# A change to a kernel

A Trainium2 kernel in raw Bass for eight cores. Each change is traced through the code before it is run; then its result is given, and at the end why.

## The inputs

From the reference program:

~~~python
kernel_name = 'mk_conv_attn_hybrid_d2_conv_nchw256_r2_8dfcd2'
~~~

The reference program's inputs, by name, type and shape, before any split over the cores:

~~~text
x: float32 [16, 128, 32, 32]
L0_conv_key_v_input_reduction: float32 [16, 128, 32, 32]
L0_conv_Wq: float32 [256, 128]
L0_conv_gq: float32 [256]
L0_conv_bq: float32 [256]
L0_conv_mq: float32 [256]
L0_conv_vq: float32 [256]
L0_conv_Wkv: float32 [32, 128]
L0_conv_gkv: float32 [32]
L0_conv_bkv: float32 [32]
L0_conv_mkv: float32 [32]
L0_conv_vkv: float32 [32]
L0_conv_Wp: float32 [128, 256]
L0_conv_gp: float32 [128]
L0_conv_bp: float32 [128]
L0_conv_mp: float32 [128]
L0_conv_vp: float32 [128]
L1_attn_ln_a_g: float32 [4, 128]
L1_attn_ln_a_b: float32 [4, 128]
L1_attn_Wq: float32 [4, 128, 256]
L1_attn_Wk: float32 [4, 128, 256]
L1_attn_Wv: float32 [4, 128, 256]
L1_attn_Wg: float32 [4, 128, 24]
L1_attn_Wo: float32 [4, 256, 128]
L1_attn_ln_f_g: float32 [2, 128]
L1_attn_ln_f_b: float32 [2, 128]
L1_attn_W1: float32 [2, 128, 256]
L1_attn_b1: float32 [2, 256]
L1_attn_W2: float32 [2, 256, 128]
L1_attn_b2: float32 [2, 128]
L1_ffn_router_w: float32 [8, 128]
L1_ffn_w1: float32 [8, 128, 128]
L1_ffn_b1: float32 [8, 128]
L1_ffn_w2: float32 [8, 128, 128]
L1_ffn_b2: float32 [8, 128]
~~~

## The kernel

This version passes the check below. Parts that the changes do not touch are left out, as marked.

~~~python
from contextlib import ExitStack
import concourse.bass as bass
import concourse.mybir as mybir
import numpy as np
F32 = mybir.dt.float32
BF16 = mybir.dt.bfloat16
F32R = mybir.dt.float32r
U32 = mybir.dt.uint32
ALU = mybir.AluOpType
ACT = mybir.ActivationFunctionType
AX = mybir.AxisListType
P = 128
CORES = 8
BATCH, C, TOK = 16, 128, 1024
IMAGES = BATCH // CORES
H, DH = 8, 32
# ... lines 17 to 21 left out
HC = P // DH
CH = H // HC
LAYERS, FFNS = 4, 2
FF = 2 * C
EXPERTS = 8
# ... lines 27 to 32 left out
LNG = WO + CH * C
LNB = LNG + 1
# ... lines 35 to 37 left out
FLNG = FB1 + CH
FLNB = FLNG + 1
# ... lines 40 to 52 left out
def build(nc, x, constants, tri, iota8, nsa_w, ffn_w, conv_wq, conv_wp, conv_wkv, conv_bn,
          moe_w1, moe_w2, moe_rw, moe_b1, moe_b2, x1_store, out):
    ctx = ExitStack()
    with ctx:
# ... lines 57 to 67 left out
        identb = sb("identb", [P, P], BF16)
        maskb = sb("maskb", [P, HC * P], BF16)
# ... lines 70 to 132 left out
        def moments(dve, src, tiles, slots, before, measured=stats_ready, ready=moments_ready):
# ... lines 134 to 210 left out
        mw1 = own_flat[:, 0:EXPERTS * C].rearrange("p (e c) -> p e c", e=EXPERTS)
        mw2 = own_flat[:, EXPERTS * C:2 * EXPERTS * C].rearrange("p (e c) -> p e c", e=EXPERTS)
# ... lines 213 to 247 left out
        def loads_and_spills(sp):
            for dst, src in ((bn[:], conv_bn), (const[:], constants[:, 0:2 * P]), (cwq_in, conv_wq.rearrange("(a p) c -> p a c", p=P)),
                             (cwp_in, conv_wp), (cwkv_in, conv_wkv)):
                sp.dma_start(dst, src).then_inc(weights_in, 16)
            sp.dma_start(xins[0], x[0]).then_inc(x_in[0], 16)
            for dst, src in ((mask_in, constants[:, C_MASK:C_MASK + HC * P]), (tri_in, tri), (iota[:], iota8)):
                sp.dma_start(dst, src).then_inc(masks_in, 16)
            sp.dma_start(xins[1], x[1]).then_inc(x_in[1], 16)
            for dst, src in ((w[:], nsa_w[:, 0:2, :]), (f_all[:], ffn_w), (mrw[:], moe_rw), (mb1[:], moe_b1), (mb2[:], moe_b2)):
                sp.dma_start(dst, src).then_inc(layer_weights_in, 16)
            for b in range(IMAGES):
                sp.wait_ge(x1_ready, G * (b + 1))
                sp.dma_start(x1_store[b], x1s[b]).then_inc(x1_spilled, 16)
        def fold_act(act):
            act.wait_ge(weights_in, 16 * FOLD_LOADS)
            nc.scalar.activation(identb[:], ident, ACT.Copy).then_inc(const_ready, 1)
# ... lines 264 to 270 left out
            nc.scalar.activation(maskb[:], mask_in, ACT.Copy)
            nc.scalar.activation(e_top[:], ident[:, 0:1], ACT.Exp, scale=0.0)
            nc.scalar.activation(trib[:], tri_in, ACT.Copy)
            nc.scalar.activation(not_first[:], ident[:, 0:1], ACT.Copy, scale=-1.0, bias=1.0)
# ... lines 275 to 289 left out
        def fold_pe(pe):
# ... lines 291 to 298 left out
            for a in range(CH):
                nc.tensor.matmul(ps[0:BIAS_PARTS, 3, a * P:(a + 1) * P], off_parts[:, :, a], identb[:], start=True, stop=True)
            nc.tensor.matmul(ps[0:BIAS_PARTS, 4, 0:C], off_parts[:, :, 2], identb[:], start=True, stop=True).then_inc(folded_t, 1)
        def fold_variance(dve):
            dve.wait_ge(weights_in, 16 * FOLD_LOADS)
            for lo, n, v in ((0, 2, VQ), (2, 1, VP), (3, 1, VKV)):
                ins = nc.vector.tensor_scalar(bn_var[:, lo:lo + n], bn[:, v:v + n], BN_EPS, None, ALU.add)
# ... lines 306 to 334 left out
        def group_statistics(dve, b):
# ... lines 336 to 342 left out
            nc.vector.scalar_tensor_tensor(gsum[:, 1:2], gmv[:, 0:1], gmv[:, 0:1], gmv[:, 1:2],
                                           ALU.mult, ALU.add).then_inc(gsum_ready, 1)
        def group_variance(dve, b):
# ... lines 346 to 350 left out
            nc.vector.scalar_tensor_tensor(gvar[:], gmom[:, 1:2], LN_EPS, gvar[:], ALU.add,
# ... lines 352 to 359 left out
        def conv_softmax(dve, b):
# ... lines 361 to 376 left out
            for a in range(pairs):
# ... lines 378 to 381 left out
                nc.vector.tensor_reduce(totals, rows, AX.X, ALU.add).then_inc(q_total, 1)
# ... lines 383 to 424 left out
        def convolutions_pool(pool):
# ... lines 426 to 431 left out
            for b in range(IMAGES):
# ... lines 433 to 438 left out
                for g in range(G):
                    some = slice(R * g, R * (g + 1))
                    pool.wait_ge(conv_moments, R * (G * b + g + 1))
                    nc.gpsimd.tensor_scalar(var_both[:, 0, some], mv[:, some, 1], LN_EPS, None, ALU.add)
                    nc.gpsimd.tensor_scalar(var_both[:, 1, some], mv[:, some, 1], 1 + LN_EPS, LN_EPS ** 2, ALU.mult,
                                            ALU.add).then_inc(conv_veps, 1)
# ... lines 445 to 512 left out
        def convolutions_act(act):
            fold_act(act)
            for b in range(IMAGES):
                for a in range(2):
                    act.wait_ge(kv_ps, 2 * b + a + 1)
                    nc.scalar.activation(kv_c[:, a * BANK:(a + 1) * BANK], ps[0:2 * DH, a, :], ACT.Identity,
                                         bias=bn_off[0:2 * DH, 3:4], scale=bn_inv[0:2 * DH, 3:4]).then_inc(kv_ready, 1)
                act.wait_ge(kmax_ready, b + 1)
                nc.scalar.activation(kv_c[0:DH, :], kv_c[0:DH, :], ACT.Exp, bias=kmax[:, 0:1]).then_inc(kexp_ready, 1)
# ... lines 522 to 555 left out
        own_ready = sem("own_ready")
# ... lines 557 to 595 left out
        experts_loaded = sem("experts_loaded")
# ... lines 597 to 623 left out
        up = big_a
# ... lines 625 to 636 left out
        SEGS = LAYERS * IMAGES * G
        PER = R * CH
        UNITS = SEGS * PER
        TILES = SEGS * R
# ... lines 641 to 657 left out
        def fht_side(seg):
            return (seg + 1) % G if seg + 1 < SEGS else seg % G
# ... lines 660 to 670 left out
        for k in range(SEGS):
            nxt = PER * (k + 1)
            last = k == SEGS - 1
            places = [(UNITS, LAST_TAIL + n) for n in range(len(TAIL))] if last else [(nxt + n, place) for n, place in TAIL]
# ... lines 675 to 685 left out
        for k in range(1, SEGS):
# ... lines 687 to 690 left out
        for s in range(UNITS + 1):
            now, parts = s < UNITS, range(unit(s)[1] + 1)
# ... lines 693 to 696 left out
        for n in range(len(TAIL)):
            X_ORDER = X_ORDER + jobs_at(UNITS, LAST_TAIL + n)
        X_USE = {key: n for n, key in enumerate(X_ORDER)}
        X_BANK = [XBANK + n % XBANKS if n < STEADY else XBANK + 2 + n % 2 for n in range(len(X_ORDER))]
        def used_before(n, bank):
            return max([m for m in range(n) if X_BANK[m] == bank], default=None)
        X_AFTER = [used_before(n, bank) for n, bank in enumerate(X_BANK)]
        LAST_KV = [max([(name, k, r) for name in ("qk", "vg") for r in range(R)], key=X_USE.get) for k in range(SEGS)]
# ... lines 705 to 727 left out
        CHUNKS_BEFORE = [sum(unit(v)[1] + 1 for v in range(u)) for u in range(UNITS + 1)]
# ... lines 729 to 734 left out
        WEIGHTED = [sum(weight_steps(m) for m in range(n)) for n in range(TILES + 1)]
        def terms_count(tile):
            return R + tile % R + 2 + (tile % R == 0)
        TERMED = [sum(2 + (m % R == 0) for m in range(n)) for n in range(TILES + 1)]
# ... lines 739 to 741 left out
        for k in range(SEGS):
            g = k % G
            slot = 0
            for r in OWN_ORDER:
                t, n = R * g + max(r, 0), max(r, 0) + 1
                q = q_tok[:, t, :].rearrange("p (h d) -> p h d", h=H).unsqueeze(1).broadcast_to([P, n, H, DH])
                if r == BEFORE:
                    keys, dst = kv_prev[:, g, 0, :].rearrange("p (h d) -> p h d", h=H).unsqueeze(1), lw[:, t, :, 0].unsqueeze(1)
                else:
                    keys, dst = kv[:, g, 0:n, 0, :].rearrange("p j (h d) -> p j h d", h=H), lg[:, t, :, 0:n].rearrange("p h j -> p j h")
                OWN_JOBS.append((r, n, slot, q, keys, dst))
                slot += n
        OWN_STEPS = R + 1
        def previous_loads(segs):
            return segs + segs // G
        NORMS = [("head", k) for k in range(G, GROUPS)]
        for k in range(SEGS):
            if has_ffn(k):
                NORMS.append(("ffn", k))
            if k + GROUPS < SEGS:
                NORMS.append(("head", k + GROUPS))
        FFN_NORMS = [k for what, k in NORMS if what == "ffn"]
        HEAD_NORMS = list(range(G, SEGS))
        UPDATES = [key for key in X_ORDER if key[0] in ("wo", "ff2")]
        UPDATES_PER_TAIL = 2
        def slots_of(seg):
            first = R * (seg % GROUPS)
# ... lines 769 to 776 stand in the diff
                  ("up", 1, 1), ("add", 0, 6), ("add", 0, 7), ("share", 1), ("gelu", 1, 1)]
        for m in range(1, GROUPS):
            more = m + 1 < GROUPS
            meanwhile = {0: [("bias", m)], 1: [("out", m - 1)]}
            if more:
                meanwhile[0] = meanwhile[0] + [("rows", m + 1)]
                meanwhile.update({2: [("norm", m + 1)], 3: [("channels", m + 1)], 4: [("logits", m + 1)], 5: [("route", m + 1)],
                                6: [("share", m + 1)]})
            for e in range(EXPERTS):
                FINISH += [("down", m, e)] + meanwhile.get(e, []) + [("add", m, e)]
                coming = (m, e + 2) if e + 2 < EXPERTS else (m + 1, e + 2 - EXPERTS)
                if coming[0] < GROUPS:
                    FINISH += [("up", *coming), ("gelu", *coming)]
        FINISH.append(("out", GROUPS - 1))
        ROWS_BANK, LOGITS_BANK, DOWN_BANK = KBANK, KBANK + 1, XBANK
        def group(g):
            return slice(R * g, R * (g + 1))
        CHANNEL_BANKS = (1,) + (ROWS_BANK,) * (GROUPS - 1)
        OUT_BANK = XBANK + 2
        def last_tail(n):
            return jobs_at(UNITS, LAST_TAIL + n)
        def hidden(seg):
            first = R * (seg % GROUPS)
            return xa[:, first:first + R, :].rearrange("p t c -> p (t c)")
        def by_gpsimd(u):
            return u // CH < TILES - 1
        def values_times_weights(engine, u):
            seg, g, r, a, t = unit(u)
            return engine.tensor_tensor(
                terms[:, u // CH % 2, a * P:(a + 1) * P, 0:R].rearrange("p (h d) j -> p h j d", h=HC),
                v_sel[:, u % VSLOTS, :].rearrange("p (h j d) -> p h j d", h=HC, j=R),
                pt[:, t, a * HC:(a + 1) * HC, R:2 * R].unsqueeze(3).broadcast_to([P, HC, R, DH]), ALU.mult)
# ... lines 809 to 815 stand in the diff
        def kv_whole(seg, a):
            return kv[:, seg % G, :, :, a * P:(a + 1) * P].rearrange("p j k (h d) -> p h (j k) d", h=HC)
        def kv_half(seg, part, a):
            return kv_part[:, seg % G, part, a * HC:(a + 1) * HC, :].rearrange("p h (x d) -> p h x d", d=DH)
        def low_part(eng, engine, seg, a, ready):
            eng.wait_ge(high_ready, CH * seg + a + 1)
            engine.tensor_tensor(kv_half(seg, 1, a), kv_whole(seg, a), kv_half(seg, 0, a).bitcast(F32),
                                 ALU.subtract).then_inc(ready, 1)
        def layers():
            with nc.Block() as block:
                @block.sync
                def _(sp):
                    loads_and_spills(sp)
                    def next_weights(i):
                        filled(sp, ("wo", GROUPS * i + GROUPS - 1, 0))
                        sp.dma_start(w[:, i % 2], nsa_w[:, (i + 2) % LAYERS, :]).then_inc(w_loaded, 16)
                        sp.wait_ge(w_loaded, 16 * (i + 1))
                    for k in range(SEGS):
                        g = k % G
                        evacuated(sp, max([("qk", k, R - 1), ("vg", k, R - 1)], key=X_USE.get))
                        sp.dma_start(kv_prev[1:P, g], kv[0:P - 1, g, R - 1]).then_inc(prev_in, 16)
                        if g:
                            sp.dma_start(kv_prev[0:1, g], kv[P - 1:P, g - 1, R - 1]).then_inc(prev_in, 16)
                        sp.wait_ge(prev_in, 16 * previous_loads(k + 1))
                        if k % GROUPS == 1 and 1 <= k // GROUPS < LAYERS - 1:
                            next_weights(k // GROUPS - 1)
                    sp.wait_ge(own_ready, OWN_STEPS * SEGS)
                    sp.dma_start(mw1, moe_w1.rearrange("e d f -> d e f")).then_inc(experts_loaded, 16)
                    sp.dma_start(mw2, moe_w2.rearrange("e f d -> f e d")).then_inc(experts_loaded, 16)
                    sp.wait_ge(x1_spilled, 16 * IMAGES)
                    for b in range(IMAGES):
                        sp.wait_ge(kdot_ready, UNITS - PER * (IMAGES - 1 - b))
                        if b:
                            sp.wait_ge(x1_back, 16 * b)
                        sp.dma_start(x2[:, T * b:T * (b + 1)], x1_store[b]).then_inc(x1_back, 16)
                    sp.wait_ge(experts_loaded, 32)
                    sp.wait_ge(x1_back, 16 * IMAGES)
                    for m in range(GROUPS):
                        b, g = divmod(m, G)
                        sp.wait_ge(outt_ready, m + 1)
                        sp.dma_start(out[b, :, g * BANK:(g + 1) * BANK], out_c[:, m * BANK:(m + 1) * BANK]).then_inc(out_stored, 16)
                @block.scalar
                def _(act):
                    def out(key, dst, src, func, last=True, **kw):
                        ins = nc.scalar.activation(dst, src, func, **kw)
                        if last:
                            ins.then_inc(act_out, 1)
                    def evacuate(key):
                        name, seg, n = key
                        g, cur = seg % G, weights_of(seg)
                        if name in DVE_KEYS:
                            return
                        bank = x_bank(key)
                        filled(act, key)
                        if name == "ht":
                            if seg % GROUPS == 0 and layer_of(seg) >= 2:
                                act.wait_ge(w_loaded, 16 * (layer_of(seg) - 1))
                            out(key, columns(g), bank.rearrange("c (r n) -> c r n", r=R), ACT.Identity,
                                bias=cur[:, LNB:LNB + 1], scale=cur[:, LNG:LNG + 1])
                        elif name == "fht":
                            f = f_all[:, ffn_of(seg)]
                            out(key, columns(fht_side(seg)), bank.rearrange("c (r n) -> c r n", r=R), ACT.Identity,
                                bias=f[:, FLNB:FLNB + 1], scale=f[:, FLNG:FLNG + 1])
                        elif name == "qt":
                            out(key, qT[:, n, g * BANK:(g + 1) * BANK], bank, ACT.Copy, scale=SCALE)
                        elif name == "kc":
                            if seg >= 2 * G:
                                act.wait_ge(s_ready, PER * (seg - g - G))
                            out(key, k_mean[:, seg // G % 2, :, g * P:(g + 1) * P], bank[:, 0:CH * P].rearrange("p (a n) -> p a n", a=CH),
                                ACT.Copy, scale=1.0 / R)
                        elif name == "vc":
                            out(key, vc[:, g * HD:(g + 1) * HD], bank[:, 0:HD], ACT.Copy, scale=1.0 / R)
                        elif name == "qk":
                            if seg >= G:
                                act.wait_ge(o_ready, R * (seg - 1))
                            out(key, q_tok[:, R * g + n, :], bank[:, 0:HD], ACT.Copy, last=False)
                            out(key, kv[:, g, n, 0, :], bank[:, HD:2 * HD], ACT.Copy)
                        elif name == "vg":
                            out(key, kv[:, g, n, 1, :], bank[:, 0:HD], ACT.Copy, last=False)
                            out(key, gates[:, R * g + n].rearrange("p a h -> p (a h)"), bank[:, HD:HD + 3 * H], ACT.Exp, scale=-1.0)
                        elif name == "ot":
                            out(key, oT[:, n, :], bank, ACT.Copy)
                        elif name == "ff1":
                            out(key, z_buf[:, n, :], bank, ACT.Identity, bias=f_all[:, ffn_of(seg), FB1 + n:FB1 + n + 1])
# ... lines 900 to 908 left out
                    def exponentials(s):
# ... lines 910 to 912 left out
                        for h in range(HC):
                            nc.scalar.activation(e_tok[:, s % 2, h, 0:n], score(s, h), ACT.Exp,
                                                 bias=max_of(s)[:, h:h + 1],
# ... lines 916 to 924 left out
                    for s in range(UNITS + 2):
                        seg, g, r, a, t = unit(s)
                        now = s < UNITS
                        q = s % PER
                        evacuate_all(s, 0)
                        if s % CH == 0 and 0 < s <= UNITS:
# ... lines 931 to 945 left out
                        if s + 1 < UNITS:
# ... lines 947 to 965 left out
                        if 1 <= s <= UNITS:
# ... lines 967 to 977 left out
                    for step, *of in FINISH:
# ... lines 979 to 981 left out
                        if step == "tail":
                            evacuate_all(UNITS, LAST_TAIL + of[0])
# ... lines 984 to 990 left out
                        elif step == "gelu":
# ... lines 992 to 996 left out
                            nc.scalar.activation(up[:, e % 2, columns_g], ps[:, k % 2, :], ACT.Gelu,
                                                 bias=mb1[:, e:e + 1]).then_inc(up_ready, 1)
# ... lines 999 to 1003 left out
                def _(pe):
# ... lines 1005 to 1009 left out
                    def project(key):
                        name, seg, n = key
                        g, cur = seg % G, weights_of(seg)
                        bank = free(key)
                        if name in ("ht", "fht"):
                            if name == "fht":
                                pe.wait_ge(normed, R * (FFN_NORMS.index(seg) + 1))
                            elif seg >= G:
                                pe.wait_ge(head_normed, R * (HEAD_NORMS.index(seg) + 1))
                            rows = hn[:, R * g:R * (g + 1)] if name == "fht" or seg < G else hn_head
                            for r in range(R):
                                last = nc.tensor.transpose(bank[:, r * P:(r + 1) * P], rows[:, r, :], ident)
                        elif name == "qt":
                            evacuated(pe, ("ht", seg, 0))
                            if seg % GROUPS == 0 and layer_of(seg) >= 2:
                                pe.wait_ge(w_loaded, 16 * (layer_of(seg) - 1))
                            last = nc.tensor.matmul(bank, cur[:, WQ + n * P:WQ + (n + 1) * P], columns(g), start=True, stop=True)
                        elif name == "kc":
                            pe.wait_ge(hm_ready, seg + 1)
                            for a in range(CH):
                                last = nc.tensor.matmul(bank[:, a * P:(a + 1) * P], cur[:, WK + a * P:WK + (a + 1) * P],
                                                        h_mean[:, g * P:(g + 1) * P], start=True, stop=True)
                        elif name == "vc":
                            last = nc.tensor.matmul(bank[:, 0:HD], h_mean[:, g * P:(g + 1) * P], cur[:, WV:WV + HD],
                                                    start=True, stop=True)
                        elif name == "qk":
                            t = R * g + n
                            evacuated(pe, ("qt", seg, 1))
                            for a in range(CH):
                                nc.tensor.transpose(bank[:, a * P:(a + 1) * P], qT[:, a, t * P:(t + 1) * P], ident)
                            last = nc.tensor.matmul(bank[:, HD:2 * HD], hT[:, tile_columns(t)], cur[:, WK:WK + HD], start=True, stop=True)
                        elif name == "vg":
# ... lines 1042 to 1049 stand in the diff
                        elif name == "wo":
                            evacuated(pe, ("ot", seg, CH - 1))
                            for r in range(R):
                                for a in range(CH):
                                    last = nc.tensor.matmul(bank[:, r * C:(r + 1) * C], oT[:, a, r * P:(r + 1) * P],
                                                            cur[:, WO + a * C:WO + (a + 1) * C], start=(a == 0), stop=(a == CH - 1))
                        elif name == "ff1":
                            evacuated(pe, ("fht", seg, 0))
                            last = nc.tensor.matmul(bank, f_all[:, ffn_of(seg), F1 + n * P:F1 + (n + 1) * P], columns(fht_side(seg)),
                                                    start=True, stop=True)
                        elif name == "ff2":
                            pe.wait_ge(leaky_ready, CH * (FFN_SEGS.index(seg) + 1))
                            for r in range(R):
                                for a in range(CH):
                                    last = nc.tensor.matmul(bank[:, r * C:(r + 1) * C], z_buf[:, a, r * P:(r + 1) * P],
                                                            f_all[:, ffn_of(seg), F2 + a * C:F2 + (a + 1) * C],
                                                            start=(a == 0), stop=(a == CH - 1))
                        last.then_inc(x_full, 1)
# ... lines 1068 to 1076 stand in the diff
                            if r == 0:
                                evacuated(pe, ("qt", seg, a))
                                evacuated(pe, ("kc", seg, 0))
                            if u:
                                pe.wait_ge(exp_ready, HC * u)
                        else:
                            pe.wait_ge(first_pair, u + 1)
                        n = (g + 1) * P
                        for h in range(2 * pair, 2 * pair + 2):
                            rows = slice(h * DH, (h + 1) * DH)
                            last = nc.tensor.matmul(score(u, h), qT[rows, a, t * P:(t + 1) * P], k_mean[rows, seg // G % 2, a, 0:n],
                                                    start=pair == 0, stop=False)
                        if pair == 0:
                            last.then_inc(first_pair, 1)
                        else:
                            for b in range(2):
                                masked = ps[:, b, :].rearrange("p (k x) -> p k x", k=PAIRS)[:, :, g * P:n]
                                last = nc.tensor.matmul(masked, identb[:], maskb[:, 0:PAIRS * P].rearrange("p (k x) -> p k x", k=PAIRS),
                                                        start=False, stop=True)
                            last.then_inc(s_ready, 1)
                    def score_pairs(u):
                        for pair in range(PAIRS):
                            score_pair(u, pair)
                    def gather(u):
                        seg, g, r, a, t = unit(u)
                        evacuated(pe, ("hot", u, g))
# ... lines 1103 to 1133 left out
                    for s in range(UNITS + 1):
                        seg, g, r, a, t = unit(s)
                        now = s < UNITS
                        ahead = s + 1 < UNITS
# ... lines 1138 to 1179 left out
                    for step, *of in FINISH:
                        m = of[0] if of else 0
                        g = m % G
                        if step == "tail":
                            project_all(UNITS, LAST_TAIL + of[0])
                        elif step == "channels":
                            pe.wait_ge(row_normed, R * (m + 1))
                            if m == 0:
                                pe.wait_ge(exp_ready, HC * UNITS)
# ... lines 1189 to 1193 left out
                        elif step == "logits":
# ... lines 1195 to 1197 left out
                            else:
                                pe.wait_ge(kdot_ready, UNITS)
                                pe.wait_ge(v_out, UNITS)
# ... lines 1201 to 1209 left out
                        elif step == "bias":
# ... lines 1211 to 1217 left out
                        elif step == "up":
                            e = of[1]
                            k = EXPERTS * m + e
                            if k == 0:
                                pe.wait_ge(experts_loaded, 32)
# ... lines 1223 to 1226 left out
                            nc.tensor.matmul(ps[:, k % 2, :], mw1[:, e, :], columns(g), start=True, stop=True).then_inc(up_ps, 1)
                        elif step == "down":
# ... lines 1229 to 1231 left out
                            if k == 0:
                                for bank in (DOWN_BANK, DOWN_BANK + 1):
                                    read_out(pe, X_ORDER[used_before(len(X_ORDER), bank)])
                            if k >= 2:
                                pe.wait_ge(down_used, R * (k - 1))
                            for r in range(R):
                                lo = g * BANK + r * P
                                last = nc.tensor.matmul(ps[:, DOWN_BANK + k % 2, r * C:(r + 1) * C], up[:, e % 2, lo:lo + P], mw2[:, e, :],
# ... lines 1240 to 1251 left out
                def _(pool):
                    def own_products(seg, jobs):
                        for k in [OWN_STEPS * seg + job for job in jobs]:
                            r, n, slot, q, keys, dst = OWN_JOBS[k]
                            if seg:
                                pool.wait_ge(own_ready, k - OWN_STEPS + 1)
# ... lines 1258 to 1265 left out
                    def norm(what, seg):
# ... lines 1267 to 1270 left out
                        nc.gpsimd.tensor_scalar(veps[:, some], mv[:, some, 1], LN_EPS, None, ALU.add).then_inc(veps_ready, 1)
# ... lines 1272 to 1283 left out
                    def ffn_offset(seg):
                        rows = xa[:, slots_of(seg)[0]:slots_of(seg)[-1] + 1, :]
                        pool.wait_ge(normed, R * (FFN_NORMS.index(seg) + 1))
                        nc.gpsimd.tensor_tensor(rows, rows, f_all[:, ffn_of(seg), FB2:FB2 + C].unsqueeze(1).broadcast_to([P, R, C]),
                                                ALU.add).then_inc(offset_ready, 1)
# ... lines 1289 to 1302 left out
                    def chained(sem, count, ins):
                        ins.then_inc(sem, 1)
                        pool.wait_ge(sem, count)
                    def open_gates(seg):
# ... lines 1307 to 1309 left out
                        nc.gpsimd.tensor_scalar(some, some, 1.0, None, ALU.add).then_inc(gates_ready, 1)
# ... lines 1311 to 1334 left out
                    def own_block_total(seg):
# ... lines 1336 to 1340 left out
                        chained(total_step, 2 * seg + 2, nc.gpsimd.tensor_tensor(total, total, own_exp[:, g, 0], ALU.add))
# ... lines 1342 to 1354 left out
                    def weights(tile):
# ... lines 1356 to 1365 left out
                        if r == R - 1:
# ... lines 1367 to 1371 left out
                            chained(weight_step, step + 2, nc.gpsimd.tensor_tensor(
                                pt[:, t, :, 0:R], pt[:, t, :, 0:R], own_w[:].unsqueeze(2).broadcast_to([P, H, R]), ALU.add))
# ... lines 1374 to 1379 left out
                        if r:
                            last = nc.gpsimd.tensor_tensor(pt[:, t, :, r - 1:r + 1], pt[:, t, :, r - 1:r + 1], pw[:, t], ALU.add)
                        else:
                            last = nc.gpsimd.tensor_tensor(pt[:, t, :, 0], pt[:, t, :, 0], pw[:, t, :, 1], ALU.add)
# ... lines 1384 to 1399 left out
                            nc.gpsimd.tensor_tensor(
                                buf[:, :, n].rearrange("p (h d) -> p h d", h=H),
                                kv_prev[:, g, 1, :].rearrange("p (h d) -> p h d", h=H),
                                pw[:, t, :, 0].unsqueeze(2).broadcast_to([P, H, DH]), ALU.mult).then_inc(term_ready, 1)
                            n += 1
                        blocks_term(tile, n)
                    def row_norm(m):
                        pool.wait_ge(row_moments, R * (m + 1))
                        nc.gpsimd.tensor_scalar(veps[:, group(m)], mv[:, group(m), 1], LN_EPS, None, ALU.add).then_inc(row_veps, 1)
                        pool.wait_ge(row_veps, m + 1)
                        nc.gpsimd.tensor_tensor(rstd[:, group(m)], veps[:, group(m)], minus_half[:, group(m)], ALU.pow).then_inc(row_rstd, 1)
                    convolutions_pool(pool)
                    pool.wait_ge(layer_weights_in, 16 * LATE_LOADS)
                    pool.wait_ge(const_ready, CONST_READY)
                    own_products(0, range(3))
                    open_gates(0)
                    window_less(0, 0)
                    selection_less(0)
                    for tile in range(TILES):
                        seg, r = divmod(tile, R)
                        ahead = seg + 1 < SEGS
                        if r < 2:
                            own_products(seg, [3 + r])
                        if r == R - 1:
                            if ahead:
                                own_products(seg + 1, range(3))
# ... lines 1426 to 1432 stand in the diff
                            window_less(seg, 1)
                            own_arguments(seg)
                        if r == R - 1 and ahead:
                            open_gates(seg + 1)
                            window_less(seg + 1, 0)
                        if tile + 1 < TILES:
                            selection_less(tile + 1)
                        if tile == 0:
                            for k in range(G, GROUPS):
                                norm("head", k)
                        if r == 0 and seg:
                            if has_ffn(seg - 1):
                                norm("ffn", seg - 1)
                                ffn_norm(seg - 1)
                                ffn_offset(seg - 1)
                            elif seg - 1 + GROUPS < SEGS:
                                norm("head", seg - 1 + GROUPS)
                        if r == R - 1:
                            if seg and has_ffn(seg - 1) and seg - 1 + GROUPS < SEGS:
                                norm("head", seg - 1 + GROUPS)
                            if seg + G < SEGS:
                                head_norm(seg + G)
                    def gap_exponential(m):
                        some = group(m % G)
                        pool.wait_ge(gap_ready, m + 1)
                        nc.gpsimd.tensor_tensor(gap[:, some], euler[:, some], gap[:, some], ALU.pow).then_inc(gap_exp, 1)
                    for step, *of in FINISH:
                        if step == "route":
                            gap_exponential(of[0])
                        elif step == "norm_ffn":
                            norm("ffn", SEGS - 1)
                            ffn_norm(SEGS - 1)
                            ffn_offset(SEGS - 1)
# ... lines 1466 to 1468 left out
                def _(dve):
# ... lines 1470 to 1475 left out
                    def block_mean(seg):
                        evacuated(dve, ("ht", seg, 0))
                        g = seg % G
                        nc.vector.tensor_reduce(h_mean[:, g * P:(g + 1) * P],
                                                hT[:].rearrange("c (r n) -> c n r", r=R)[:, g * P:(g + 1) * P, :],
                                                AX.X, ALU.add).then_inc(hm_ready, 1)
                    def largest(u):
                        if u < UNITS:
                            dve.wait_ge(s_ready, u + 1)
                            nc.vector.tensor_reduce(max_of(u).rearrange("p (k b) -> p k b", k=PAIRS), scores(u), AX.X, ALU.max, negate=True).then_inc(negmax_ready, 1)
# ... lines 1486 to 1499 left out
                    def selected_scores(u):
                        seg, g, r, a, t = unit(u)
                        dve.wait_ge(kdot_ready, u + 1)
                        nc.vector.tensor_reduce(lg[:, t, a * HC:(a + 1) * HC, R:2 * R], prod[:, u % 2], AX.X, ALU.add).then_inc(sel_ready, 1)
# ... lines 1504 to 1506 left out
                    def hide_first(tile):
                        seg, g, r, t = local(tile)
                        dve.wait_ge(sel_ready, CH * (tile + 1))
                        if g == 0:
                            nc.vector.tensor_scalar(lg[:, t, :, R:2 * R], lg[:, t, :, R:2 * R], first_mask[:, 0:1], None,
                                                    ALU.add).then_inc(masked_ready, 1)
                    def selection_max(tile):
# ... lines 1514 to 1516 left out
                        dve.wait_ge(own_ready, OWN_STEPS * seg + OWN_ORDER.index(r) + 1)
# ... lines 1518 to 1520 left out
                    def selection_sum(tile):
                        dve.wait_ge(sel_exp, tile + 1)
                        nc.vector.tensor_reduce(sums[:, local(tile)[3], 1, :], ex[:, tile % 2], AX.X, ALU.add).then_inc(sel_sum, 1)
                    def selected_values(u):
                        dve.wait_ge(weight_step, WEIGHTED[TILES])
# ... lines 1526 to 1531 left out
                    def add_terms(tile):
# ... lines 1533 to 1540 left out
                        nc.vector.tensor_reduce(o_tok[:, r, :], terms[:, tile % 2, :, 0:terms_count(tile)],
                                                AX.X, ALU.add).then_inc(o_ready, 1)
                    def own_scores(seg, jobs):
                        for k in [OWN_STEPS * seg + job for job in jobs]:
                            _, n, slot, _, _, dst = OWN_JOBS[k]
                            dve.wait_ge(own_mul, k + 1)
                            nc.vector.tensor_reduce(dst, own_prod[:, slot:slot + n].rearrange("p j (h d) -> p j h d", h=H),
                                                    AX.X, ALU.add).then_inc(own_ready, 1)
                    def own_block_score(seg):
                        g = seg % G
                        dve.wait_ge(own_ready, OWN_STEPS * (seg + 1))
                        nc.vector.tensor_reduce(neg_last[:, g, 0], lg[:, R * g + R - 1, :, 0:R], AX.X, ALU.add).then_inc(mean_step, 1)
# ... lines 1553 to 1559 left out
                    def window_max(seg, half):
                        g = seg % G
                        dve.wait_ge(own_ready, OWN_STEPS * seg + (3 if half == 0 else OWN_STEPS))
                        for r in (2 * half, 2 * half + 1):
                            t = R * g + r
                            if r == 0:
                                before = seg + (seg + 1) // G
                                nc.vector.tensor_reduce(lw[:, t, :, 1], own_prod[:, 0].rearrange("p (h d) -> p h d", h=H), AX.X,
                                                        ALU.add).then_inc(win_first, 1)
                                if g == 0:
                                    nc.vector.tensor_scalar(lw[:, t, :, 0], lw[:, t, :, 0], first_mask[:, 0:1], None,
                                                            ALU.add).then_inc(win_first, 1)
# ... lines 1572 to 1574 left out
                    def window_sum(seg, half):
                        lo = R * (seg % G) + 2 * half
                        dve.wait_ge(win_exp, 2 * seg + half + 1)
                        nc.vector.tensor_reduce(sums[:, lo:lo + 2, 2, :], lw[:, lo:lo + 2], AX.X, ALU.add).then_inc(win_sum, 1)
                    def add_to_residual(key):
# ... lines 1580 to 1583 left out
                        nc.vector.tensor_tensor(hidden(seg), x_bank(key), hidden(seg), ALU.add).then_inc(xa_ready, 1)
# ... lines 1585 to 1588 left out
                    def leaky(seg):
# ... lines 1590 to 1593 left out
                    def expert_rows(m):
                        some = group(m)
                        dve.wait_ge(x1_back, 16 * (m // G + 1))
                        dve.wait_ge(xa_ready, UPDATES.index(("ff2", SEGS - GROUPS + m, 0)) + 1)
                        link(nc.vector.tensor_tensor(x2[:, some], x2[:, some], xa[:, some], ALU.add))
                        for t in slots_of(m):
                            nc.vector.bn_stats(stats[:, t, :], x2[:, t, :]).then_inc(row_stats, 1)
                        for t in slots_of(m):
                            dve.wait_ge(row_stats, t + 1)
                            nc.vector.bn_aggr(mv[:, t, :], stats[:, t, :]).then_inc(row_moments, 1)
                    def expert_norm(m):
# ... lines 1605 to 1611 left out
                        link(nc.vector.tensor_tensor(x2[:, group(m)], x2[:, group(m)], hn2[:, group(m % G)], ALU.add))
                    def route(m):
# ... lines 1614 to 1632 left out
                        dve.wait_ge(gap_exp, m + 1)
                        link(nc.vector.tensor_scalar(share0[:, some], gap[:, some], 1.0, None, ALU.add))
                        link(nc.vector.reciprocal(share0[:, some], share0[:, some]))
                        link(nc.vector.tensor_tensor(share1[:, some], gap[:, some], share0[:, some], ALU.mult))
                        for part, pick in ((share0, pick0), (share1, pick1)):
                            ins = nc.vector.tensor_tensor(pick[:, some], pick[:, some],
                                                          part[:, some].unsqueeze(2).broadcast_to([P, R, EXPERTS]), ALU.mult)
                        link(ins)
                        nc.vector.tensor_tensor(share[:, some], pick0[:, some], pick1[:, some], ALU.add).then_inc(share_ready, 1)
                        dve.wait_ge(share_ready, m + 1)
                    convolutions_dve(dve)
                    dve.wait_ge(const_ready, CONST_READY)
                    x1_moments(dve, IMAGES - 1, 0)
                    x1_rows(dve, IMAGES - 1, 0)
                    x1_moments(dve, IMAGES - 1, 1)
                    block_mean(0)
                    x1_rows(dve, IMAGES - 1, 1)
                    dve.wait_ge(conv_normed, CONV_ROWS[1])
                    largest(0)
                    for k in range(G, GROUPS):
                        moments(dve, xa, slots_of(k), slots_of(k), R * NORMS.index(("head", k)))
                    for s in range(UNITS + 4):
                        now = s < UNITS
                        seg, q = s // PER, s % PER
                        tail = seg - 1 if now and seg >= 1 else None
                        ahead = seg + 1 if now and seg + 1 < SEGS else None
# ... lines 1659 to 1668 stand in the diff
                        if s % CH and s >= 5:
                            add_terms((s - 5) // CH)
                        if q == 5 and ahead is not None:
                            block_mean(ahead)
                        if q == 7 and ffn:
                            leaky(tail)
                        if now:
                            if WHOLE_UNITS[seg % G] <= q < WHOLE_UNITS[seg % G] + CH:
                                low_part(dve, nc.vector, seg, q - WHOLE_UNITS[seg % G], low_ready)
                            if q == 2:
                                own_scores(seg, range(3))
                                window_max(seg, 0)
                            if q == 4:
                                own_scores(seg, [3])
                            if q == 6:
                                own_scores(seg, [4])
                                own_block_score(seg)
                                window_max(seg, 1)
                        if tail is not None:
                            if q == 4:
                                add_to_residual(("wo", tail, 0))
                        if s % CH and 3 <= s <= UNITS + 1:
                            tile = (s - 3) // CH
                            if tile % CH == 0:
                                window_sum(tile // R, tile % R // 2)
                            selection_sum(tile)
                        if 1 <= s <= UNITS:
                            selected_products(s - 1)
                            selected_scores(s - 1)
                        if s % CH and 3 <= s <= UNITS + 1:
                            reciprocals((s - 3) // CH)
                        if s % CH == 0 and 2 <= s <= UNITS:
# ... lines 1701 to 1709 stand in the diff
                        m = of[0] if of else 0
                        if step == "tail":
                            for key in last_tail(of[0]):
                                if key in UPDATES:
                                    add_to_residual(key)
                        elif step == "leaky":
                            leaky(SEGS - 1)
                        elif step == "rows":
                            expert_rows(m)
                        elif step == "norm":
                            expert_norm(m)
                        elif step == "route":
                            route(m)
                        elif step == "bias":
                            dve.wait_ge(b2_ps, m + 1)
                            rows = x2[:, group(m)].rearrange("p t c -> p (t c)")
                            nc.vector.tensor_tensor(rows, ps[:, LOGITS_BANK, :], rows, ALU.add).then_inc(acc_ready, 1)
                        elif step == "add":
                            e = of[1]
                            k = EXPERTS * m + e
                            dve.wait_ge(down_ps, k + 1)
                            dve.wait_ge(acc_ready, m + 1)
                            for r in range(R):
                                t, at = R * (m % G) + r, R * m + r
                                if e:
                                    dve.wait_ge(down_used, R * (k - 1) + r + 1)
                                nc.vector.scalar_tensor_tensor(x2[:, at, :], ps[:, DOWN_BANK + k % 2, r * C:(r + 1) * C], share[:, t, e:e + 1],
                                                               x2[:, at, :], ALU.mult, ALU.add).then_inc(down_used, 1)
            fresh()
        layers()
        with nc.Block() as block:
            @block.sync
            def _(sp):
                sp.wait_ge(out_stored, 16 * IMAGES * G)
# ... lines 1744 to 1755 left out
def kernel(**inputs):
# ... lines 1757 to 1782 left out
    shared = {
# ... lines 1784 to 1787 left out
        "moe_w1": mo("w1"), "moe_w2": mo("w2"), "moe_rw": mo("router_w").T,
# ... lines 1789 to 1800 left out
~~~

## The check

Each version is built for the chip and then run in the instruction-level simulator with its race detector on. The run must end, and the outputs must be finite and agree with the reference within bounds. A version can fail by a data race, a semaphore race, a deadlock, NaN or inf, wrong values, a read of memory that it has not written, or a refusal by the build. The simulator fills memory that was never written with NaN and refuses most reads of bytes that still belong to an earlier tile.

## Change 1, to the kernel above

~~~diff
--- before.py
+++ after.py
@@ -769,8 +769,8 @@
             return range(first, first + R)
         FINISH = [("channels", 0), ("up", 0, 0), ("up", 0, 1), ("logits", 0), ("gelu", 0, 0), ("gelu", 0, 1),
                   ("down", 0, 0), ("up", 0, 2), ("tail", 0), ("route", 0), ("tail", 1), ("share", 0), ("down", 0, 1), ("gelu", 0, 2),
-                  ("norm_ffn",), ("bias", 0), ("up", 0, 3), ("tail", 2), ("add", 0, 0), ("tail", 3), ("tail", 4), ("gelu", 0, 3),
-                  ("down", 0, 2), ("up", 0, 4), ("add", 0, 1), ("leaky",), ("down", 0, 3), ("up", 0, 5), ("gelu", 0, 4),
+                  ("norm_ffn",), ("bias", 0), ("up", 0, 3), ("add", 0, 0), ("gelu", 0, 3),
+                  ("down", 0, 2), ("up", 0, 4), ("add", 0, 1), ("tail", 2), ("tail", 3), ("tail", 4), ("leaky",), ("down", 0, 3), ("up", 0, 5), ("gelu", 0, 4),
                   ("add", 0, 2), ("rows", 1), ("add", 0, 3), ("tail", 5), ("gelu", 0, 5), ("norm", 1), ("down", 0, 4), ("up", 0, 6),
                   ("down", 0, 5), ("up", 0, 7), ("add", 0, 4), ("channels", 1), ("gelu", 0, 6), ("logits", 1),
                   ("add", 0, 5), ("gelu", 0, 7), ("down", 0, 6), ("up", 1, 0), ("route", 1), ("gelu", 1, 0), ("down", 0, 7),
@@ -809,7 +809,6 @@
         def values_used(eng, units):
             eng.wait_ge(vdot_pool, units)
         PARTS = 2
-        WARM = (6, 10)
         WHOLE_UNITS = (2 * CH, CH)
         def gathered_whole(u):
             return u % PER < WHOLE_UNITS[unit(u)[1]]
@@ -1042,8 +1041,6 @@
                             last = nc.tensor.matmul(bank[:, 0:HD + 3 * H], hT[:, tile_columns(R * g + n)], cur[:, WV:WV + HD + 3 * H],
                                                     start=True, stop=True)
                         elif name == "ot":
-                            if n == 0:
-                                keep_warm(bank, WARM[g])
                             pe.wait_ge(o_ready, R * (seg + 1))
                             for r in range(R):
                                 last = nc.tensor.transpose(bank[:, r * P:(r + 1) * P], o_tok[:, r, n * P:(n + 1) * P], ident)
@@ -1068,9 +1065,6 @@
                     def project_all(u, place):
                         for key in jobs_at(u, place):
                             project(key)
-                    def keep_warm(bank, count):
-                        for n in range(count):
-                            nc.tensor.matmul(bank, identb[:], maskb[:], start=True, stop=True)
                     def score_pair(u, pair):
                         seg, g, r, a, t = unit(u)
                         if pair == 0:
@@ -1426,7 +1420,7 @@
                             own_block_total(seg)
                         gate(tile)
                         weights(tile)
-                        if tile == TILES - 2:
+                        if tile == TILES - 3:
                             row_norm(0)
                         terms_of(tile)
                         if r == 1:
@@ -1659,10 +1653,10 @@
                         ffn = tail is not None and has_ffn(tail)
                         if q == 0 and G <= seg <= SEGS and has_ffn(seg - 2) and s <= UNITS:
                             add_to_residual(("ff2", seg - 2, 0))
-                        largest(s + 1)
                         if now:
                             candidates(s, 0)
                             candidates(s, 1)
+                        largest(s + 1)
                         if s == UNITS + 2:
                             selected_values(UNITS - 2)
                             selected_values(UNITS - 1)
@@ -1701,9 +1695,9 @@
                             tile = (s - 2) // CH
                             hide_first(tile)
                             selection_max(tile)
+                        if s == UNITS - 4:
+                            expert_rows(0)
                         if s == UNITS - 1:
-                            expert_rows(0)
-                        if s == UNITS:
                             evacuated(dve, ("e", UNITS - 2, G - 1))
                             expert_norm(0)
                     for step, *of in FINISH:
~~~

### Trace

1. The diff, hunk by hunk.
 - FINISH: `("tail", 2)`, `("tail", 3)`, `("tail", 4)` move behind `("add", 0, 1)`. PE and Scalar are affected, with the x banks, `down_used`, `up_ps` and `up_ready`.
 - `WARM` is removed.
 - In `project`, branch "ot", the call `keep_warm(bank, WARM[g])` is removed. It touched the PSUM x bank of the key.
 - The definition of `keep_warm` is removed. It read `identb` and `maskb`.
 - Pool: `row_norm(0)` moves from tile TILES-2 to TILES-3. It touches `row_moments`, `row_veps`, `row_rstd`, `veps`, `rstd`.
 - Vector: `largest(s + 1)` moves behind the two `candidates(s, ...)` calls. It touches `s_ready`, `negmax_ready` and the score banks.
 - Vector: `expert_rows(0)` moves from s == UNITS-1 to s == UNITS-4, and `expert_norm(0)` with its wait moves from s == UNITS to s == UNITS-1. They touch `x2`, `xa`, `stats`, `mv`, `x1_back`, `xa_ready`, `row_stats`, `row_moments`.

2. Constants. BATCH/CORES gives IMAGES = 2. H = 8 and HC = 128/32 = 4, so CH = 2. The code slices `out[b, :, g * BANK:(g + 1) * BANK]` over 1024 tokens with one 512-column fp32 bank, so G = 2 and GROUPS = 4. R is 4 (512 columns in tiles of 128). SEGS = 4·2·2 = 16, PER = 8, UNITS = 128, TILES = 64, OWN_STEPS = R + 1 = 5.

3. FINISH. Can the moved tails close a cycle? On PE the new order is down(0,1), up(0,3), down(0,2), up(0,4), tail 2. down(0,2) has k = 2 and waits `down_used` >= R·1 = 4, which add(0,0) supplies. On Vector, add(0,0) precedes add(0,1), and both stand before tail 2, so neither needs a moved tail. add(0,1) needs `down_ps` >= 2 from down(0,1), which PE issues earlier. up(0,4) goes into bank 0, whose earlier content up(0,2) is taken by gelu(0,2), ahead of gelu(0,3) on Scalar. The tail order 2, 3, 4, leaky is kept. No cycle shows in the printed lines.

4. Side of `hT` in the tail. Does the late "fht" overwrite columns that up(0, e) reads? `fht_side(15)` returns `seg % G` = 1, while up(0, e) reads `columns(0)`. channels(1) still stands after tail 4. The later placement therefore does not meet those reads.

5. `keep_warm`. Does anything use its result? It wrote the bank with `start=True, stop=True`, and then the "ot" transposes write all R·P = 512 columns of the same bank. No `then_inc` was attached, so no semaphore count changes. The Trainium skill's TensorE page says idle gaps throttle the PE clock; that costs time and alters no value. Closed by `nc.tensor.transpose(bank[:, r * P:(r + 1) * P], ...)`.

6. `largest(s + 1)` behind `candidates(s, ...)`. At s = 0, `largest(0)` ran before the loop, so `largest(1)` now follows candidates of unit 0. The body of `candidates` is left out, as is the PE schedule at lines 1138 to 1179, so a dependence of `candidates(s)` on the next unit cannot be read off. Nothing printed makes one.

7. `expert_rows(0)` at s = 124. What must have happened for its first wait? The line is `dve.wait_ge(x1_back, 16 * (m // G + 1))`, so `x1_back` >= 16. The increments come from the sync engine: `sp.dma_start(x2[:, T * b:T * (b + 1)], x1_store[b]).then_inc(x1_back, 16)`. On that queue the instructions in front are, in order:
 - `sp.wait_ge(own_ready, OWN_STEPS * SEGS)`, which is 5·16 = 80;
 - two expert loads into `mw1` and `mw2`;
 - `sp.wait_ge(x1_spilled, 16 * IMAGES)`;
 - for b = 0, `sp.wait_ge(kdot_ready, UNITS - PER * (IMAGES - 1 - b))`, which is 128 - 8 = 120.

8. Is kdot_ready >= 120 satisfied by s = 124? Vector calls `selected_products(s - 1)` and then `selected_scores(s - 1)`, which waits `kdot_ready` >= s for unit s - 1. After s = 120, unit 119 is counted, so 120 is reached. This wait is harmless.

9. Is own_ready >= 80 satisfied by s = 124? The increment is in `own_scores`: one `.then_inc(own_ready, 1)` per job, with k = 5·seg + job. The calls are at q == 2 (jobs 0 to 2), q == 4 (job 3) and q == 6 (job 4). For seg 15 the loop has s = 120 + q:
 - s = 122: counts 76, 77, 78;
 - s = 124: count 79, called earlier in the same trip than `expert_rows(0)`;
 - s = 126: count 80.

 So at the wait in trip 124 the value can be at most 79.

10. Could another instruction bring the count to 80? `own_block_score` waits `own_ready` >= 5·(seg + 1) straight after job 4, `window_max(seg, 0)` waits 5·seg + 3 after job 2, and Pool reads it as `k - OWN_STEPS + 1`. All of these fit exactly one increment per job. An extra increment would make these counts wrong for every segment. The 80th is Vector's own instruction at s = 126.

11. Could `x1_back` be raised another way? The only printed increment is the load in step 7, behind the sync engine's wait for 80. Vector stalls at s = 124 on `x1_back` >= 16, the sync engine stalls on `own_ready` = 79 < 80, and 80 needs Vector to reach s = 126. The cycle is closed with two engines and has no dependence on timing.

12. The old place: at s = 127 job 4 of segment 15 had already been issued at s = 126, so the sync engine could pass. The wait for 80 exists because `mw1` and `mw2` lie in `own_flat`, so the load must follow the own-block work.

13. The other wait in `expert_rows(0)`, `xa_ready` for ("ff2", 12, 0): `add_to_residual(("ff2", seg - 2, 0))` runs at q == 0 of seg 14, s = 112. It is met and plays no part.

14. Pool at tile 61: `row_norm(0)` waits `row_moments` >= 4, which comes from `expert_rows(0)`. Its own job for r = 1 is issued earlier in that tile by `own_products(seg, [3 + r])`. Pool thus also stalls, as a consequence of Vector's stall. Later trips and FINISH are not reached.

15. Weighing. The tail reorder and the removal of `keep_warm` close on the printed lines; the `candidates` order rests partly on lines left out. The early `expert_rows(0)` meets a wait whose producer is gated by Vector's own instruction two trips later, on every schedule. The forecast is a deadlock between Vector at s = 124 and the sync engine at `own_ready` >= 80, with Pool stuck behind them.

Verdict before the run: it deadlocks (chance of passing: 2 in 100).

### Result

The version deadlocked.

~~~text
DeadlockException: Deadlock detected!
simulate(): machine quiescent with 21 timeline(s) still parked — deadlock:
  core 0 I-11158: parked on SemWait { wait: SyncWait { sync_type: semaphore, id: 178, ant_name: Some("hot0_ready"), wait_mode: sem_ge_imm, wait_value: Some(187), wait_reg: None }, receive_overhead_ns: 29 }
  core 0 I-134: parked on SemWait { wait: SyncWait { sync_type: semaphore, id: 164, ant_name: Some("own_ready"), wait_mode: sem_ge_imm, wait_value: Some(80), wait_reg: None }, receive_overhead_ns: 0 }
  core 0 I-13994: parked on SemWait { wait: SyncWait { sync_type: semaphore, id: 190, ant_name: Some("sel_sum"), wait_mode: sem_ge_imm, wait_value: Some(62), wait_reg: None }, receive_overhead_ns: 35 }
  core 0 I-17302: parked on SemWait { wait: SyncWait { sync_type: semaphore, id: 205, ant_name: Some("x1_back"), wait_mode: sem_ge_imm, wait_value: Some(16), wait_reg: None }, receive_overhead_ns: 11 }
  core 0 I-3631: parked on SemWait { wait: SyncWait { sync_type: semaphore, id: 177, ant_name: Some("negmax_ready"), wait_mode: sem_ge_imm, wait_value: Some(127), wait_reg: None }, receive_overhead_ns: 8 }
[cut]
~~~

## Trying a fix

Steps 9 to 11 found it: Vector waits x1_back >= 16 in trip 124, while sync waits own_ready >= 80, issued in trip 126. Pool waits sel_sum >= 62, due in trip 125. The rows belong in trip UNITS-2, with Pool's row_norm(0) behind tile 61's terms, window and own arguments.

~~~diff
--- before.py
+++ after.py
@@ -1421,6 +1421,4 @@
                         gate(tile)
                         weights(tile)
-                        if tile == TILES - 3:
-                            row_norm(0)
                         terms_of(tile)
                         if r == 1:
@@ -1430,4 +1428,6 @@
                             open_gates(seg + 1)
                             window_less(seg + 1, 0)
+                        if tile == TILES - 3:
+                            row_norm(0)
                         if tile + 1 < TILES:
                             selection_less(tile + 1)
@@ -1696,5 +1696,5 @@
                             hide_first(tile)
                             selection_max(tile)
-                        if s == UNITS - 4:
+                        if s == UNITS - 2:
                             expert_rows(0)
                         if s == UNITS - 1:
~~~

In trip 126 own_scores job 4 issues count 80 before expert_rows(0), so sync can load x2. Pool issues its job at the top of tile 61, and row_norm(0) then holds back only selection_less(62), which likely needs selection_max(62) from the same trip anyway. The main risk is expert_norm(0) in trip 127: its wait for ("e", 126, 1) and its buffer rest on left-out lines, as does the candidates order. Passing is more likely than not. Chance of passing: 70 in 100.

The patched version passed the check.

The passing run confirms that `expert_rows(0)` in trip 126 ends the deadlock; no chip ran it. It cures the fault, giving up two of the three trips gained. The moved `row_norm(0)` was not tested alone and delays all later Pool work, not "only selection_less(62)". That Pool makes the `sel_sum` wait was a guess at a left-out line. Moving sync's `own_ready` wait and expert loads behind the `x1_store[0]` load would also break this cycle; whether the memory of `x2` is free by then rests on left-out lines.

## Why change 1 failed

The rule comes from the code's waits and increments: two in-order instruction streams must not each wait for a count that the other issues later. Before the change, Vector issued its last `own_scores` job one trip ahead of `expert_rows(0)`, which protected these lines. A chip would hang too, since its engines also meet only through semaphores.

The trace in hindsight. Steps 7 to 11 decided it, and they hold. Step 7's list leaves out the waits of the layer loop, which also stand in front of the load; the patched version leaves them there and passes. Steps 6 and 3 leaned on left-out lines (`candidates`, the PE schedule, parts of FINISH). The failing run stops before FINISH, so it does not settle step 3, and it runs the order of step 6 only up to trip 124. The patched version keeps both changes, which bears both steps out. Step 14's `row_moments` wait is not in the printed part of the message. The wait for the count that `selection_sum(61)` raises in Vector's trip 125 may be Pool's, so Pool may have stopped in tile 61 ahead of `row_norm(0)`. The patched version also keeps `expert_norm(0)` at UNITS - 1, a move that the trace did not examine.

To carry over. When a consumer is moved earlier on one engine, walk the producer's queue from its top and check that no wait ahead of the producing instruction needs, directly or through another engine, a count which the consumer's own engine issues only after the new place.
